# A change to a kernel

A Trainium2 kernel in raw Bass. Each change is traced through the code before it is run; then its result is given, and at the end why.

## The inputs

From the reference program:

~~~python
kernel_name = 'mk_gnn_resnorm_d4_gnn_r32_65c6c1'
~~~

The reference program's inputs, by name, type and shape:

~~~text
x: float32 [3125, 128]
src: int32 [53125]
dst: int32 [53125]
edge_attr_9: float32 [53125, 9]
edge_weight: float32 [53125]
L0_gnn_W_in: float32 [128, 128]
L0_gnn_b_in: float32 [128]
L0_gnn_Wq: float32 [128, 128]
L0_gnn_bq: float32 [128]
L0_gnn_Wk: float32 [128, 128]
L0_gnn_bk: float32 [128]
L0_gnn_Wv: float32 [128, 128]
L0_gnn_bv: float32 [128]
L2_gnn_W: float32 [128, 128]
L2_gnn_att_src: float32 [4, 32]
L2_gnn_att_dst: float32 [4, 32]
L2_gnn_bias: float32 [128]
L2_gnn_gamma: float32 [128]
L2_gnn_beta: float32 [128]
L3_gnn_w0: float32 [32, 1, 32]
L3_gnn_w1: float32 [32, 1, 32]
L3_gnn_w2: float32 [32, 1, 32]
L3_gnn_w3: float32 [32, 1, 32]
L3_gnn_w4: float32 [32, 1, 32]
~~~

## The kernel

This version passes the check below. Parts that the changes do not touch are left out, as marked.

~~~python
import numpy as np
import concourse.bass as bass
from concourse import mybir
from contextlib import ExitStack
F32 = mybir.dt.float32
I32 = mybir.dt.int32
BF16 = mybir.dt.bfloat16
ALU = mybir.AluOpType
ACT = mybir.ActivationFunctionType
AX = mybir.AxisListType.X
P = 128
N = 3125
E = 53125
D = 128
G = 4
GE = G * P
NG = 2 * -(-E // (2 * GE))
EP = NG * GE
TN = -(-N // P)
NC = TN * P
TW = TN + 1
# ... lines 22 to 28 left out
RING = 4
FIRST_FILLS, FILLS = 6, TN + 1
# ... lines 31 to 33 left out
S = 4
T = NG * G // S
R = P // S
# ... lines 37 to 63 left out
def begin(nc, d, c):
    with Stage(nc, "begin") as s:
        names = ("cur", "prv", "src", "src_t", "dst_t", "before_t", "to_node", "from_node", "after", "grow", "trash_i")
        cur, prv, src, src_t, dst_t, before_t, to_node, from_node, after, grow, trash_i = (
            s.sb(name, [P, T * S], I32) for name in names)
# ... lines 69 to 82 left out
        block_ends = s.sb("block_ends", [1, TN], I32)
        below = s.sb("below", [1, TN, NG])
        need_f = s.sb("need_f", [1, TN])
# ... lines 86 to 163 left out
        def _(pe):
            def transpose(q):
# ... lines 166 to 170 left out
                for t in tiles:
                    last = nc.tensor.transpose(p_xt[q % 2][:, t, :], c.x[:, q * Q + t, :], c.ident[:])
                last.then_inc(transposed, 1)
# ... lines 174 to 196 left out
        def _(pool):
# ... lines 198 to 207 left out
            nc.gpsimd.iota(block_ends[:], pattern=[[P, TN]], base=P, channel_multiplier=0).then_inc(iotas, 1)
# ... lines 209 to 213 left out
        def _(dve):
# ... lines 215 to 262 left out
            chain(nc.vector.tensor_scalar(c.first[:], by_slot[:], first_base[:], 1.0, ALU.is_equal, ALU.subtract),
# ... lines 264 to 267 left out
            chain(nc.vector.tensor_scalar(c.first[:], c.first[:], MASK, None, ALU.mult),
# ... lines 269 to 278 left out
            chain(nc.vector.tensor_tensor(below[:], bc(group_bases[:], 1, TN), bc(block_ends[:], 2, NG), ALU.is_lt))
# ... lines 280 to 282 left out
def fill_unit(sp, d, c, n):
    if n >= 2:
        sp.wait_ge(c.fill_done[n % 2], 16 * (n // 2))
        sp.sem_inc(c.filled, 1)
# ... lines 287 to 294 left out
    def __init__(self, s, width, loads, stores, clear, ready, hidden=None):
        self.w_row = s.sb("w_row", [P, width])
        self.width, self.loads, self.stores, self.clear, self.ready, self.hidden = (
            width, loads, stores, clear, ready, hidden)
# ... lines 299 to 309 left out
    table.clear, table.ready = clear, lambda chain: None
# ... lines 311 to 330 left out
    table.clear, table.ready = clear, ready
    return table
def settle(nc, d, c, name, copies, divide=None, inner=None, make_table=None, out=None, scatters=(), clean=(),
           clean_late=(), paired=False):
    with Stage(nc, name) as s:
        Q, two = 4, range(2)
        quads = [(k, min(k + Q, TN)) for k in range(0, TN, Q)]
        QUADS = len(quads)
        LAST = 1 if inner else 0
        y = [s.sb(f"y{k}", [P, Q, D]) for k in range(3)]
        stats = s.sb("stats", [P, TN, 6])
        moments = s.sb("moments", [P, TN, 2])
        std, scale, shift = (s.sb(n, [P, TN]) for n in ("std", "scale", "shift"))
# ... lines 344 to 350 left out
        if inner:
            bias_gamma_beta = s.sb("rows3", [P, 3, D])
            x_beta = s.sb("x_beta", [P, TN, D])
# ... lines 354 to 372 left out
        evens = [sum((min(z, TN) - a + 1) // 2 for a, z in quads[:q]) for q in range(QUADS + 1)]
        odds = [sum((min(z, TN) - a) // 2 for a, z in quads[:q]) for q in range(QUADS + 1)]
        block = s.block()
        @block.sync
        def _(sp):
# ... lines 378 to 380 left out
            if table:
# ... lines 382 to 387 left out
                for q, (a, z) in enumerate(quads):
# ... lines 389 to 397 left out
            if out is not None:
                for q, (a, z) in enumerate(quads):
                    sp.wait_ge(applied, q + 1)
                    if z < TN:
# ... lines 402 to 407 left out
        def _(pool):
            if table:
                first, second = table.clear(c)
                first.then_inc(cleared, 1)
# ... lines 412 to 414 left out
            for g in scatters:
                for half in two:
                    scatter_half(pool, d, c, g, half)
            if inner:
                if not paired:
                    pool.wait_ge(params, 48)
                for a, z in quads:
                    for k in two if paired else ():
                        own = slice(a * P, z * P)
                        nc.gpsimd.tensor_tensor(c.acc[:, k, own], c.acc[:, k, own], c.acc[:, k + 2, own],
# ... lines 425 to 438 left out
        def _(pe):
            def flip(q):
                if not 0 <= q < QUADS:
                    return
                a, z = quads[q]
# ... lines 444 to 451 left out
                for t in range(a, z):
                    for k in range(copies):
                        last = nc.tensor.matmul(p_y[q % 2][:, t - a, :], c.acc[:, k, t * P:(t + 1) * P], c.ident[:],
                                                start=k == 0, stop=k == copies - 1)
                last.then_inc(flipped, 1)
            def transpose(q):
                if not (table and 0 <= q < QUADS):
                    return
                a, z = quads[q]
# ... lines 461 to 463 left out
                for t in range(a, z):
                    last = nc.tensor.transpose(p_xt[q % len(p_xt)][:, t - a, :], c.x[:, t, :], c.ident[:])
                last.then_inc(transposed, 1)
            def multiply(q):
                if not (table and 0 <= q < QUADS):
                    return
                a, z = quads[q]
# ... lines 471 to 491 left out
        def _(act):
            def root(q, n):
                if not 0 <= q < QUADS:
                    return
                a, z = quads[q]
                act.wait_ge(measured[n], q + 1)
                nc.scalar.activation(std[:, a:z], moments[:, a:z, 1], ACT.Sqrt, bias=eps[:]).then_inc(rooted[n], 1)
            def apply(q, n):
                if not 0 <= q < QUADS:
                    return
                a, z = quads[q]
                act.wait_ge(scaled[n], q + 1)
                for t in range(a, z):
                    last = nc.scalar.activation(c.x[:, t, :] if n == LAST else y[q % 3][:, t - a, :], y[q % 3][:, t - a, :],
                                                ACT.Identity, scale=scale[:, t:t + 1], bias=shift[:, t:t + 1])
                last.then_inc(applied if n == LAST else normed, 1)
            def turned(q):
                if not (table and 0 <= q < QUADS):
                    return
                a, z = quads[q]
                act.wait_ge(transposed, q + 1)
                if q >= 2:
                    act.wait_ge(multiplied, quads[q - 2][1])
# ... lines 515 to 518 left out
            def odd_rows(q):
                if not (table and 0 <= q < QUADS):
                    return
                a, z = quads[q]
# ... lines 523 to 537 left out
        def _(dve):
# ... lines 539 to 544 left out
            def measure(q, n):
                a, z = quads[q]
                chain(*[nc.vector.bn_stats(stats[:, t, :], y[q % 3][:, t - a, :]) for t in range(a, z)])
                for t in range(a, z):
                    last = nc.vector.bn_aggr(moments[:, t, :], stats[:, t, :])
                last.then_inc(measured[n], 1)
            def take(q):
                if not 0 <= q < QUADS:
                    return
                a, z = quads[q]
# ... lines 555 to 558 left out
                if divide:
                    chain(nc.vector.tensor_scalar(den[:, 0:size, :], p_den[q % 2][:, 0:size, 0:heads], epsilon, 1.0e-30,
                                                  ALU.add, ALU.max))
                    chain(nc.vector.reciprocal(den[:, 0:size, :], den[:, 0:size, :]))
                    order = "p t d h" if pattern == "(d h)" else "p t h d"
                    by_head = f"p t {pattern} -> {order}"
                    chain(nc.vector.tensor_tensor(
                        out_y[:, 0:size, :].rearrange(by_head, h=heads), bank[:, 0:size, :].rearrange(by_head, h=heads),
                        bc(den[:, 0:size, :], 2 if pattern == "(d h)" else 3, D // heads), ALU.mult))
                    dve.sem_inc(taken, 1)
                    other = bc(bias_gamma_beta[:, 0, :], 1, size) if inner else c.x[:, a:z, :]
                    chain(nc.vector.tensor_tensor(out_y[:, 0:size, :], out_y[:, 0:size, :], other, ALU.add))
                else:
                    chain(nc.vector.tensor_tensor(out_y[:, 0:size, :], bank[:, 0:size, :], c.x[:, a:z, :], ALU.add))
                    dve.sem_inc(taken, 1)
                measure(q, 0)
            def scales(q, n):
                if not 0 <= q < QUADS:
                    return
                a, z = quads[q]
                dve.wait_ge(rooted[n], q + 1)
                chain(nc.vector.reciprocal(scale[:, a:z], std[:, a:z]))
                nc.vector.scalar_tensor_tensor(shift[:, a:z], moments[:, a:z, 0], -1.0, scale[:, a:z], ALU.mult,
                                               ALU.mult).then_inc(scaled[n], 1)
            def regain(q):
                if not 0 <= q < QUADS:
                    return
                a, z = quads[q]
                own = y[q % 3][:, 0:z - a, :]
                dve.wait_ge(normed, q + 1)
                chain(nc.vector.tensor_tensor(own, own, bc(bias_gamma_beta[:, 1, :], 1, z - a), ALU.mult))
                dve.wait_ge(shifted, q + 1)
                chain(nc.vector.tensor_tensor(own, own, x_beta[:, a:z, :], ALU.add))
                measure(q, 1)
            def even_rows(q):
                if not (table and 0 <= q < QUADS):
                    return
                a, z = quads[q]
                if q >= 2:
                    dve.wait_ge(stored[q % 2], 16 * len(table.stores) * (q // 2))
                for t in range(0, z - a, 2):
                    dve.wait_ge(multiplied, a + t + 1)
                    nc.vector.tensor_copy(rows[q % 2][:, t, :], p_rows[0][:]).then_inc(rows_even, 1)
            chain(nc.vector.memset(eps[:], EPS))
            if inner:
                dve.wait_ge(params, 48)
            for i in range(QUADS + LAST + 2):
                take(i)
                if table and i == 1:
                    dve.wait_ge(loaded, 16 * len(table.loads))
                    table.ready(chain)
                    dve.sem_inc(weights, 1)
                if LAST:
                    scales(i - 1, 1)
                else:
                    even_rows(i - 1)
                scales(i, 0)
                if LAST:
                    even_rows(i - 2)
                    regain(i)
            dve.wait_ge(applied, QUADS)
def pipeline(engine, slot, ahead, behind=0):
    assert behind <= RING
    first = 1
    last = (NG - ahead) // RING
    for g in range(-ahead, first * RING):
        slot(g // RING, g % RING)
    with engine.Fori(first, last) as turn:
        for place in range(RING):
            slot(turn, place)
    for g in range(last * RING, NG + behind):
        slot(g // RING, g % RING)
def later(turn, place, k):
    return turn + (place + k) // RING, (place + k) % RING
def read_bases(engine, bases, registers, g):
    engine.reg_load(registers, bases[0:1, bass.ds(g * G, G)])
    return [engine.snap(r, min_val=0, max_val=NC - 1) for r in registers]
def inside(turn, place):
    return not isinstance(turn, int) or 0 <= turn * RING + place < NG
def scattered_by(slot):
    late = FILLS - FIRST_FILLS + 1
    if slot <= late:
# ... lines 641 to 652 stand in the diff
                                c.add[:, g * G + t:g * G + t + 1], None).then_inc(c.scattered[b], 16)
def stream_softmax(nc, d, c, name, H, window, table, V0, scatter):
    dots = H == 8
    WD, TD, HD = window.shape[1], table.shape[1], D // H
    with Stage(nc, name) as s:
        ring, two, streams = range(RING), range(2), range(S)
        brk = s.sb("brk", [P, T * P + 1], BF16)
        win = [s.sb(f"win{b}", [P, S, WD]) for b in ring]
        gat = [s.sb(f"gat{b}", [P, S, TD]) for b in ring]
        away = s.sb("away", [P, S, P])
        pick = [s.sb(f"pick{b}", [P, S, P]) for b in ring]
        pick_t = [s.sb(f"pick_t{b}", [P, S, P]) for b in two]
        gaps = [s.sb(f"gaps{b}", [P, P + 1]) for b in two]
        run = s.sb("run", [P, P])
        top = [s.sb(f"top{b}", [P, P]) for b in two]
        ends = s.sb("ends", [P, 2])
        step_up = s.sb("step_up", [P, 1])
        decay = [s.sb(f"decay{b}", [P, 1]) for b in ring]
        decay_s = s.sb("decay_s", [P, S])
        less = s.sb("less", [P, P])
        prob_t = s.sb("prob_t", [P, P])
        msg = [s.sb(f"msg{b}", [P, S, D]) for b in two]
        spread = s.sb("spread", [P, P])
        ref = s.sb("ref", [R, 3, S])
        late = s.sb("late", [R, 3, S])
        most = s.sb("most", [R, 3])
        factor = s.sb("factor", [R, 3, S])
        p_pick = s.ps("p_pick", [P, S, P])
        p_score = s.ps("p_score", [P, P])
        p_back = s.ps("p_back", [P, P + S])
        p_prob, p_alpha = p_back[:, 0:P].rearrange("p (s r) -> p s r", s=S), p_back[:, P:P + S]
        p_sum = [s.ps(f"p_sum{b}", [P, S, P]) for b in two]
        p_more = [s.ps(f"p_den{b}", [P, P + 3 * G]) for b in two]
        p_den = [p_more[b][:, 0:P] for b in two]
        p_ends = p_score[0:R, 0:2 * S].rearrange("p (s k) -> p s k", s=S)
        p_factor = p_pick[:].rearrange("p s e -> p (s e)")[:, 0:3 * S].rearrange("p (i s) -> p i s", i=3)
        p_own = p_pick[:].rearrange("p s e -> p (s e)")[:, 4 * S:4 * S + 3]
        if dots:
            p_exp = s.ps("p_exp", [P, S, D])
            prod = s.sb("prod", [P, S, D])
            score = [s.sb(f"score{b}", [P, S, R]) for b in two]
            back = [s.sb(f"back{b}", [P, P + S]) for b in two]
            prob = [back[b][:, 0:P].rearrange("p (s r) -> p s r", s=S) for b in two]
        else:
            raw = [s.sb(f"raw{b}", [P, P]) for b in two]
            prob = [s.sb(f"prob{b}", [P, S, R]) for b in ring]
            alpha = [s.sb(f"alpha{b}", [P, S]) for b in ring]
            score = s.sb("score", [P, P])
        if scatter:
            p_add = [p_more[b][:, P:].rearrange("p (t k) -> p t k", t=G) for b in two]
            key_row = [s.sb(f"key_row{b}", [P, GE]) for b in ring]
            earlier = s.sb("earlier", [P, GE])
            same = [s.sb(f"same{t}", [P, (t + 1) * P], BF16) for t in range(G)]
            repeats = s.sb("repeats", [P, G])
            to_f = s.sb("to_f", [P, G])
            keyed = [s.sem(f"keyed{b}") for b in ring]
            same_ready, chosen, added, targets, sums = (s.sem(n) for n in (
                "same_ready", "chosen", "added", "targets", "sums"))
        ready = [s.sem(f"ready{b}") for b in ring]
        gathered = [s.sem(f"gathered{b}") for b in ring]
        brk_in = [s.sem(f"brk_in{k}") for k in two]
        (passed, began, gapped, awayed, picked, flipped, evacuated, expanded, multiplied, scored, turned, ran, topped,
         risen, rested, lowered, decayed, masked, exped, returned, copied, probs, messages, summed,
         done) = (s.sem(n) for n in (
             "passed", "began", "gapped", "awayed", "picked", "flipped", "evacuated", "expanded", "multiplied", "scored",
             "turned", "ran", "topped", "risen", "rested", "lowered", "decayed", "masked", "exped", "returned",
             "copied", "probs", "messages", "summed", "done"))
        joined, asked, given, chained, fetched = (s.sem(n) for n in ("joined", "asked", "given", "chained", "fetched"))
        EARLY = 8
        STARTS = 3 + (2 if dots else 0) + (2 if scatter else 0)
        pattern = "p t (d h) -> p t d h" if dots else "p t (h d) -> p t h d"
        block = s.block()
        def waiting(engine):
            def wait(counter, turn, b, n=1, steps=1):
                engine.wait_ge(counter, turn * (RING * steps) + (b * steps + n))
            return wait
        def at_least(turn, b, n):
            return not isinstance(turn, int) or turn * RING + b >= n
        @block.sync
        def _(sp):
            def load(turn, b):
                g = turn * RING + b
                if not (isinstance(turn, int) and turn == 0):
# ... lines 736 to 738 left out
                if scatter:
                    if not (isinstance(turn, int) and turn == 0):
# ... lines 741 to 757 left out
            if scatter:
                for n in (FILLS, FILLS + 1):
                    sp.wait_ge(c.fill_done[n % 2], 16 * (n // 2))
                    sp.sem_inc(c.filled, 1)
# ... lines 762 to 765 left out
        def _(pool):
            AHEAD = 3
            issued = 0
            for g in range(-AHEAD, NG):
                ahead, b = g + AHEAD, (g + AHEAD) % RING
                if ahead < NG:
                    if ahead >= RING:
                        pool.wait_ge(messages, ahead - RING + 1)
                    pool.sem_inc(passed, 1)
# ... lines 775 to 779 left out
                while scatter and issued < scattered_by(g):
                    part, half = issued // 2, issued % 2
                    if half == 0:
# ... lines 783 to 785 left out
                    scatter_half(pool, d, c, part, half)
                    issued += 1
        @block.scalar
        def _(act):
# ... lines 790 to 807 left out
            def given_back(turn, b):
# ... lines 809 to 819 left out
                for t in streams:
                    last = nc.scalar.activation(prob[b][:, t, :], p_prob[:, t, :], ACT.Identity,
                                                scale=c.count[:, bass.ds((turn * RING + b) * S + t, 1)])
                last.then_inc(probs, 1)
# ... lines 824 to 840 left out
            def gap(turn, b):
                if isinstance(turn, int) and turn * RING + b == 0:
                    act.wait_ge(brk_in[0], S * 16)
                elif not (isinstance(turn, int) and (turn * RING + b + 1) * P < EARLY * P + 1):
# ... lines 845 to 858 left out
        def _(dve):
# ... lines 860 to 874 left out
            def target(turn, b):
                wait(chosen, turn, b)
                own = bass.ds((turn * RING + b) * G, G)
                nc.vector.tensor_tensor(c.to[:, own], to_f[:], c.trash[:, own], ALU.add).then_inc(targets, 1)
# ... lines 879 to 912 left out
            def first_top(turn, b):
                if at_least(turn, b, 1):
                    wait(rested, turn, b, 0)
                nc.vector.scalar_tensor_tensor(ends[:, 0:1], top[b % 2][:, 0:1],
                                               c.first[:, bass.ds(turn * RING + b, 1)], ends[:, 0:1],
# ... lines 918 to 939 left out
            def accumulate(turn, b):
# ... lines 941 to 947 left out
                for t in streams:
                    at = c.acc[:, t, bass.ds(bases[t], P)]
                    nc.vector.scalar_tensor_tensor(at, at, kept[:, t:t + 1], p_sum[b % 2][:, t, :], ALU.mult,
                                                   ALU.add).then_inc(done, 1)
                for t in streams:
                    own = slice(t * R, (t + 1) * R)
                    at = c.den[own, bass.ds(bases[t], P)]
                    nc.vector.scalar_tensor_tensor(at, at, decay[b][own, :], p_den[b % 2][own, :], ALU.mult,
# ... lines 956 to 1002 left out
            dve.sem_inc(asked, 1)
# ... lines 1004 to 1007 left out
            for i in range(3):
                at = [c.acc[:, t, bass.ds(borders[i + 1], 1)] for t in streams]
                own = c.den[:, bass.ds(borders[i + 1], 1)]
                chain(*[nc.vector.tensor_tensor(at[t], at[t], p_factor[:, i, t:t + 1], ALU.mult) for t in streams],
                      nc.vector.tensor_tensor(own, own, p_own[:, i:i + 1], ALU.mult))
        @block.tensor
        def _(pe):
            wait = waiting(pe)
            def flip(turn, b):
# ... lines 1017 to 1019 left out
                for t in streams:
                    last = nc.tensor.transpose(p_pick[:, t, :], pick[b][:, t, :], c.ident[:])
                last.then_inc(flipped, 1)
            def expand(turn, b):
# ... lines 1024 to 1027 left out
                for t in streams:
                    last = nc.tensor.matmul(p_exp[:, t, :], pick_t[b % 2][:, t, :], win[b][:, t, :], start=True,
                                            stop=True)
                last.then_inc(expanded, 1)
# ... lines 1032 to 1037 left out
            def sum_scores(turn, b):
# ... lines 1039 to 1046 left out
                for t in streams:
                    last = nc.tensor.matmul(p_score[t * R:(t + 1) * R, :], win[b][:, t, :], pick_t[b % 2][:, t, :],
                                            start=False, stop=True)
                last.then_inc(turned, 1)
            def add_weights(turn, b):
# ... lines 1052 to 1054 left out
                for t in range(G):
                    for u in range(t, G):
                        last = nc.tensor.matmul(p_add[b % 2][:, t, :], same[u][:, t * P:(t + 1) * P],
                                                c.w_parts[:, bass.ds((turn * RING + b) * G + u, 1), :],
                                                start=u == t, stop=u == G - 1)
                last.then_inc(added, 1)
# ... lines 1061 to 1068 left out
            def sum_up(turn, b):
# ... lines 1070 to 1076 left out
                for t in streams:
                    last = nc.tensor.matmul(p_den[b % 2][t * R:(t + 1) * R, :], prob[b % len(prob)][:, t, :], pick[b][:, t, :],
                                            start=True, stop=True)
                last.then_inc(summed, 1)
            if dots:
                order = [(1, turn_scores), (2, expand), (0, sum_up), (2, add_weights if scatter else None), (3, flip),
                         (1, give_back)]
            else:
                order = [(2, sum_scores), (3, flip), (1, give_back), (0, sum_up)]
            def slot(turn, b):
                for k, stage in order:
                    if stage and inside(*later(turn, b, k)):
                        stage(*later(turn, b, k))
            pe.wait_ge(began, STARTS)
            pipeline(pe, slot, 3)
            pe.wait_ge(chained, 1)
            pe.wait_ge(lowered, NG)
            for t in streams:
                last = nc.tensor.matmul(p_ends[:, t, :], c.ident[:, t * R:(t + 1) * R], ends[:], start=True, stop=True)
            last.then_inc(joined, 1)
            pe.wait_ge(given, 1)
            nc.tensor.matmul(p_factor, spread[0:R, :], factor[:], start=True, stop=True)
            for t in streams:
                last = nc.tensor.matmul(p_own[t * R:(t + 1) * R, :], c.ident[0:R, 0:R], factor[:, :, t], start=True,
                                        stop=True)
            last.then_inc(joined, 1)
def propagate(nc, d, c, scatters):
    SLOTS, KEEP = 3, 6
    TAIL, HALF, EXTRA = TN - 1, P // 2, TN
    order = list(range(12)) + [TAIL] + list(range(12, TAIL))
    BANK, CH = 512, 448
    chunks = [(k, min(k + CH, N)) for k in range(0, N, CH)]
    wide = [(k, min(k + BANK, N)) for k in range(0, N, BANK)]
    pieces = [(k * CH, NC if k == len(chunks) - 1 else k * CH + CH) for k in range(len(chunks))]
    assert (TAIL - KEEP) % SLOTS == 0 and N - TAIL * P <= HALF and len(chunks) == len(wide)
    assert NC - pieces[-1][0] <= BANK
    pairs = len(chunks) // 2
    spare = 2 * pairs * CH
    with Stage(nc, "prop") as s:
        kept = [s.sb(f"kept{k}", [P, NC])[:] for k in range(KEEP - 2)] + [c.acc[:, 3, 0:NC], c.den[:, 0:NC]]
        tail = s.sb("tail", [P, (pairs + 1) * CH])
        ring = [s.sb(f"ring{k}", [P, NC]) for k in range(SLOTS)]
        h_cross = s.sb("h_cross", [NG, D])
        extra, whole = ring[0][0:NG, :], ring[1][0:NG, :]
        h = c.acc[:, 2, 0:NC].rearrange("p (t f) -> p t f", f=D)
        ht, x01 = c.acc[:, 0, 0:NC], c.acc[:, 1, 0:NC]
        p_h = s.ps("p_h", [P, len(chunks) * BANK])
        p_chunk = [p_h[:, n * BANK:n * BANK + z - a] for n, (a, z) in enumerate(chunks)]
        p_t = s.ps("p_t", [P, 4, P])
        p_fold = p_t[:].rearrange("p t e -> p (t e)")
        x_flipped, x01_ready, h_ready, evacuated, block_done, flipped, tail_in = (
            s.sem(n) for n in ("x_flipped", "x01_ready", "h_ready", "evacuated", "block_done", "flipped", "tail_in"))
        x_stored, h_crossed, extra_in, gathered, folded, added, scattered = (
            s.sem(n) for n in ("x_stored", "h_crossed", "extra_in", "gathered", "folded", "added", "scattered"))
        kept_in = [s.sem(f"kept_in{k}") for k in range(KEEP)]
        landed = [s.sem(f"landed{k}") for k in range(SLOTS)]
        used = [s.sem(f"used{k}") for k in range(SLOTS)]
        block = s.block()
        turns = (TAIL - KEEP) // SLOTS
        quads = [(k, min(k + 4, TN)) for k in range(0, TN, 4)]
        SOON = len(quads) - 3
        back = list(range(SOON, len(quads))) + list(range(SOON))
        A = d.A[0:NC * NC].rearrange("(k p r) -> k p r", k=TN, p=P)
        half_rows = d.A[0:TRASH].rearrange("(n r) -> n r", r=NC // 2)
        halves = [slice(k * (NC // 2), (k + 1) * (NC // 2)) for k in range(2)]
        @block.sync
        def _(sp):
            def load_kept(k):
                sp.dma_start(kept[k], A[k]).then_inc(kept_in[k], 16)
            def load_tail():
                by_pair = A[TAIL][0:HALF, 0:spare].rearrange("p (j o r) -> o p j r", o=2, r=CH)
                for o in range(2):
                    sp.dma_start(tail[o * HALF:(o + 1) * HALF, 0:pairs * CH].rearrange("p (j r) -> p j r", r=CH),
                                 by_pair[o]).then_inc(tail_in, 16)
                sp.dma_start(tail[0:HALF, pairs * CH:pairs * CH + N - spare],
                             A[TAIL][0:HALF, spare:N]).then_inc(tail_in, 16)
            def load_ring(i, k):
                slot, turn = (k - KEEP) % SLOTS, (k - KEEP) // SLOTS
                sp.wait_ge(used[slot], i * turns + (turn + 1))
                sp.dma_start(ring[slot][:], A[k]).then_inc(landed[slot], 16)
# ... lines 1157 to 1178 stand in the diff
                    load_ring(i, k)
        @block.gpsimd
        def _(pool):
            for g in scatters:
                for half in range(2):
                    scatter_half(pool, d, c, g, half)
# ... lines 1185 to 1193 stand in the diff
                                        bass.IndirectOffsetOnAxis(ap=c.halves[:, k:k + 1],
                                                                  axis=0)).then_inc(gathered, 16)
            pool.wait_ge(added, len(pieces))
            for k in range(2):
                pool.indirect_dma_start(half_rows, bass.IndirectOffsetOnAxis(ap=c.halves[:, k:k + 1], axis=0),
                                        whole[:, halves[k]], None).then_inc(scattered, 16)
            pool.wait_ge(scattered, 32)
        @block.tensor
        def _(pe):
            def flip_back(i, q):
                a, z = quads[q]
                needs = min(q + 2, len(chunks))
                before = back.index(q)
                if q >= SOON:
                    pe.wait_ge(evacuated, i * len(chunks) + needs)
                else:
                    pe.wait_ge(evacuated, (i + 1) * len(chunks) + needs)
                pe.wait_ge(h_ready, i * len(quads) + (SOON + before))
                for t in range(a, z):
# ... lines 1213 to 1224 stand in the diff
                    rows = kept[k]
                else:
                    slot, turn = (k - KEEP) % SLOTS, (k - KEEP) // SLOTS
                    pe.wait_ge(landed[slot], (i * turns + (turn + 1)) * 16)
                    rows = ring[slot][:]
                if k % 4 == 0:
                    pe.wait_ge(h_ready, i * len(quads) + (k // 4 + 1))
                for n, (a, z) in enumerate(chunks):
                    if k == 0:
                        pe.wait_ge(evacuated, i * len(chunks) + (n + 1))
                    last = nc.tensor.matmul(p_chunk[n], h[:, k, :], rows[:, a:z], start=k == 0, stop=ends)
                    if k == 0 and n in (1, 3, 5):
                        flip_back(i, SOON + n // 2)
                    if ends:
                        last.then_inc(block_done, 1)
                        if n >= 3:
                            flip_back(i, n - 3)
                if k >= KEEP and not ends:
                    last.then_inc(used[slot], 1)
                elif ends:
                    pe.wait_ge(block_done, (i + 1) * len(chunks))
                    pe.sem_inc(used[slot], 1)
            for a, z in quads:
                for t in range(a, z):
                    last = nc.tensor.transpose(p_h[:, t * P:(t + 1) * P], c.x[:, t, :], c.ident[:])
                last.then_inc(x_flipped, 1)
# ... lines 1251 to 1257 stand in the diff
                if n:
# ... lines 1259 to 1265 stand in the diff
            with pe.Fori(1, STEPS) as i:
                for k in order:
                    if k == TAIL:
                        tail_block(i)
                    else:
                        row_block(i, k, k == TAIL - 1)
        @block.vector
        def _(dve):
            def evacuate(i, n):
                a, z = chunks[n]
                dve.wait_ge(block_done, i * len(chunks) + (n + 1))
                if z == N:
                    own = slice(TAIL * P, N)
                    nc.vector.scalar_tensor_tensor(ht[:, TAIL * P + HALF:N + HALF], p_chunk[n][:, TAIL * P - a:N - a],
                                                   1.0 - ALPHA, x01[:, own], ALU.mult, ALU.add)
                nc.vector.scalar_tensor_tensor(ht[:, a:z], p_chunk[n], 1.0 - ALPHA, x01[:, a:z], ALU.mult,
                                               ALU.add).then_inc(evacuated, 1)
            nc.vector.memset(ht[:, N:TAIL * P + HALF], 0.0)
            nc.vector.memset(ht[:, N + HALF:NC], 0.0)
            for q, (a, z) in enumerate(wide):
                dve.wait_ge(x_flipped, q + 1)
                nc.vector.tensor_scalar(x01[:, a:z], p_h[:, a:z], ALPHA, None, ALU.mult).then_inc(x01_ready, 1)
                if q >= SOON:
                    nc.vector.tensor_copy(ht[:, a:z], p_h[:, a:z]).then_inc(x01_ready, 1)
                if z == N:
                    nc.vector.tensor_copy(ht[:, a + HALF:z + HALF], p_h[:, a:z]).then_inc(x01_ready, 1)
            dve.sem_inc(evacuated, len(chunks))
            dve.wait_ge(gathered, 32)
# ... lines 1294 to 1299 stand in the diff
                    evacuate(i, n)
        @block.scalar
        def _(act):
            for a, z in quads[0:SOON]:
                nc.scalar.copy(h[:, a:z, :], c.x[:, a:z, :]).then_inc(h_ready, 1)
            with act.Fori(0, STEPS) as i:
                for n, q in enumerate(back):
                    a, z = quads[q]
                    act.wait_ge(flipped, i * len(quads) + (n + 1))
                    nc.scalar.copy(h[:, a:z, :], p_t[:, 0:z - a, :]).then_inc(h_ready, 1)
def tensor_edges(nc, d, c):
    a, b6, c6 = 10 ** -0.5, 30 ** -0.5, 2 * 30 ** -0.5
    with Stage(nc, "tp") as s:
        ring, two = range(RING), range(2)
        NT = NG * G
        attr = s.sb("attr", [P, NT, 9])
        mat = s.sb("mat", [P, NT, 3, 3])
        gat = [s.sb(f"gat{b}", [P, G, TPW]) for b in ring]
        away = s.sb("away", [P, GE])
        pick = [s.sb(f"pick{b}", [P, G, P]) for b in ring]
        msg = [s.sb(f"msg{b}", [P, G, 5, P]) for b in two]
        p_sum = [s.ps(f"p_sum{b}", [P, G, P]) for b in two]
        attr_in, passed, chained, awayed, picked, messages, summed, done = (
            s.sem(n) for n in ("attr_in", "passed", "chained", "awayed", "picked", "messages", "summed", "done"))
        gathered = [s.sem(f"gathered{b}") for b in ring]
        block = s.block()
        @block.sync
        def _(sp):
            sp.dma_start(attr[:], d.attr).then_inc(attr_in, 16)
            sp.wait_ge(attr_in, 16)
        @block.gpsimd
        def _(pool):
            for g in range(NG):
                b = g % RING
                if g >= RING:
                    pool.wait_ge(messages, (g - RING + 1) * 6)
                pool.sem_inc(passed, 1)
                for t in range(G):
                    pool.indirect_dma_start(
                        gat[b][:, t, :], None, d.tp_rows,
                        bass.IndirectOffsetOnAxis(ap=c.index[:, g * G + t:g * G + t + 1],
                                                  axis=0)).then_inc(gathered[b], 16)
        @block.scalar
        def _(act):
            def slot(turn, b):
                turn, b = later(turn, b, 2)
                if not inside(turn, b):
                    return
                g = turn * RING + b
                for t in range(G):
                    nc.scalar.activation(away[:, t * P:(t + 1) * P], c.iota[:], ACT.Abs,
                                         bias=c.back[:, bass.ds(g * G + t, 1)]).then_inc(awayed, 1)
                act.wait_ge(awayed, (g + 1) * G)
                if not (isinstance(turn, int) and turn == 0):
                    act.wait_ge(summed, turn * RING + (b - RING + 1))
                nc.scalar.activation(pick[b][:], away[:].rearrange("p (t e) -> p t e", t=G), ACT.Relu,
                                     scale=-1.0, bias=1.0).then_inc(picked, 1)
                act.wait_ge(picked, g + 1)
            pipeline(act, slot, 2)
        @block.vector
        def _(dve):
            count = [0]
            def chain(instruction):
                count[0] += 1
                instruction.then_inc(chained, 1)
                dve.wait_ge(chained, count[0])
            def message(turn, b):
                g = turn * RING + b
                dve.wait_ge(gathered[b], (turn + 1) * (G * 16))
                y = attr[:, bass.ds(g * G, G), :]
                m = mat[:, bass.ds(g * G, G), :, :]
                row, o = gat[b], msg[b % 2]
                nc.vector.tensor_tensor(o[:, :, 0, :], row[:, :, 0:D], bc(y[:, :, 0], 2, D),
                                        ALU.mult).then_inc(messages, 1)
                nc.vector.tensor_tensor(o[:, :, 1, U:].rearrange("p t (w k) -> p t w k", k=3),
                                        bc(row[:, :, D:D + U], 3, 3), bc(y[:, :, 1:4], 2, U),
                                        ALU.mult).then_inc(messages, 1)
                nc.vector.tensor_tensor(o[:, :, 1:4, 0:U],
                                        row[:, :, D + U:D + 4 * U].rearrange("p t (j w) -> p t j w", j=3),
                                        bc(y[:, :, 1:4], 3, U), ALU.mult).then_inc(messages, 1)
# ... lines 1380 to 1384 left out
            def accumulate(turn, b):
# ... lines 1386 to 1388 left out
                for t in range(S):
                    if t > 1:
                        dve.wait_ge(done, g * S + (t - 1))
                    elif t == 0 and not (isinstance(g, int) and g == 0):
                        dve.wait_ge(done, g * S)
                    at = c.acc[:, t % 2, bass.ds(bases[t], P)]
                    nc.vector.tensor_tensor(at, at, p_sum[b % 2][:, t, :], ALU.add).then_inc(done, 1)
# ... lines 1396 to 1411 left out
        def _(pe):
            def slot(turn, b):
# ... lines 1414 to 1416 left out
                if not (isinstance(g, int) and g < 2):
                    pe.wait_ge(done, turn * (RING * G) + (b - 1) * G)
                for t in range(G):
                    for k in range(5):
                        last = nc.tensor.matmul(p_sum[b % 2][:, t, :], msg[b % 2][:, t, k, :], pick[b][:, t, :],
                                                start=k == 0, stop=k == 4)
                last.then_inc(summed, 1)
# ... lines 1424 to 1437 left out
        self.after = args["after"]
# ... lines 1439 to 1457 left out
def build(nc, args, out):
# ... lines 1459 to 1470 left out
    with Stage(nc, "all") as s:
# ... lines 1472 to 1478 left out
        c.first = s.sb("first", [P, T])
# ... lines 1480 to 1485 left out
        c.need = s.sb("need", [1, TN], I32)
# ... lines 1487 to 1492 left out
        with Stage(nc, "matrix") as matrix:
            c.to, c.add = matrix.sb("to", [P, NG * G], I32), matrix.sb("add", [P, NG * G])
            c.scattered = [matrix.sem(f"scattered{b}") for b in range(RING)]
            c.landed = matrix.sem("landed")
# ... lines 1497 to 1523 left out
    after = np.concatenate([dst[1:], np.full(1, NC, np.int32)])
# ... lines 1525 to 1555 left out
~~~

## The check

Each version is built for the chip and then run in the instruction-level simulator with its race detector on. The run must end, and the outputs must be finite and agree with the reference within bounds. A version can fail by a data race, a semaphore race, a deadlock, NaN or inf, wrong values, a read of memory that it has not written, or a refusal by the build. The simulator fills memory that was never written with NaN and refuses most reads of bytes that still belong to an earlier tile.

## Change 1, to the kernel above

~~~diff
--- before.py
+++ after.py
@@ -641,12 +641,14 @@
         return 2 * ((slot + RING - 1) // RING)
     begun = 2 * ((late + RING - 1) // RING)
     return begun + (2 * BESIDE_GATHERS - begun) * (slot - late) // (NG - 1 - late)
+LAG = 2
+def land(pool, c, g):
+    pool.wait_ge(c.scattered[g % RING], (g // RING + 1) * (G * 16))
+    pool.sem_inc(c.landed, 1)
 def scatter_half(pool, d, c, g, half):
     b = g % RING
-    if half == 0:
-        if g >= RING:
-            pool.wait_ge(c.scattered[b], g // RING * (G * 16))
-            pool.sem_inc(c.landed, 1)
+    if half == 0 and g >= LAG:
+        land(pool, c, g - LAG)
     for t in (2 * half, 2 * half + 1):
         pool.indirect_dma_start(d.A.rearrange("(n o) -> n o", o=1),
                                 bass.IndirectOffsetOnAxis(ap=c.to[:, g * G + t:g * G + t + 1], axis=0),
@@ -1157,22 +1159,21 @@
             sp.dma_start(d.x_rows.rearrange("(t p) f -> p t f", p=P), c.x[:, 0:TN, :]).then_inc(x_stored, 16)
             for k in range(SLOTS):
                 sp.sem_inc(used[k], 1)
-            for k in range(TN):
+            for k in range(TAIL):
                 sp.wait_ge(c.landed, sp.value_load(c.need[0:1, k:k + 1], min_val=1, max_val=NG))
                 if k < KEEP:
                     load_kept(k)
                 elif k < TAIL:
                     load_ring(0, k)
-                else:
-                    load_tail()
             sp.wait_ge(c.landed, NG)
             sp.wait_ge(used[0], turns + 1)
             sp.dma_start(extra, d.A[NC * NC:TRASH].rearrange("(p r) -> p r", p=NG)).then_inc(extra_in, 16)
+            load_tail()
             sp.wait_ge(x_stored, 16)
             sp.wait_ge(scattered, 32)
-            sp.wait_ge(block_done, len(chunks))
             for k in range(KEEP):
                 load_kept(k)
+            sp.wait_ge(block_done, len(chunks))
             load_tail()
             with sp.Fori(1, STEPS) as i:
                 for k in range(KEEP, TAIL):
@@ -1185,9 +1186,8 @@
             pool.wait_ge(x_stored, 16)
             pool.indirect_dma_start(h_cross[:], None, d.x_rows,
                                     bass.IndirectOffsetOnAxis(ap=c.crossing[:], axis=0)).then_inc(h_crossed, 16)
-            for g in range(NG - RING, NG):
-                pool.wait_ge(c.scattered[g % RING], (g // RING + 1) * (G * 16))
-                pool.sem_inc(c.landed, 1)
+            for g in range(NG - LAG, NG):
+                land(pool, c, g)
             pool.wait_ge(used[1], turns + 1)
             for k in range(2):
                 pool.indirect_dma_start(whole[:, halves[k]], None, half_rows,
@@ -1213,12 +1213,15 @@
                     last = nc.tensor.transpose(p_t[:, t - a, :], ht[:, t * P:(t + 1) * P], c.ident[:])
                 last.then_inc(flipped, 1)
             def tail_block(i):
-                pe.wait_ge(tail_in, 48 if isinstance(i, int) else 96)
+                first = isinstance(i, int)
+                pe.wait_ge(tail_in, 48 if first else 96)
                 pe.wait_ge(h_ready, i * len(quads) + len(quads))
                 for n, (a, z) in enumerate(chunks):
                     own = slice(n % 2 * HALF, (n % 2 + 1) * HALF)
                     at = n // 2 * CH
-                    nc.tensor.matmul(p_chunk[n], h[own, TAIL, :], tail[own, at:at + z - a], start=False, stop=False)
+                    last = nc.tensor.matmul(p_chunk[n], h[own, TAIL, :], tail[own, at:at + z - a], start=False, stop=first)
+                    if first:
+                        last.then_inc(block_done, 1)
             def row_block(i, k, ends):
                 if k < KEEP:
                     pe.wait_ge(kept_in[k], 16 if isinstance(i, int) else 32)
@@ -1251,7 +1254,7 @@
             pe.wait_ge(x01_ready, len(wide) + 4)
             for k in range(TAIL):
                 row_block(0, k, False)
-            tail_block(0)
+            pe.wait_ge(h_ready, len(quads))
             pe.wait_ge(extra_in, 16)
             pe.wait_ge(h_crossed, 16)
             for n, ((a, z), (b, e)) in enumerate(zip(chunks, pieces)):
@@ -1259,7 +1262,8 @@
                     pe.wait_ge(added, n)
                 nc.tensor.matmul(p_fold[0:NG, 0:e - b], c.same_row[:], extra[:, b:e], start=True,
                                  stop=True).then_inc(folded, 1)
-                nc.tensor.matmul(p_chunk[n], h_cross[:], extra[:, a:z], start=False, stop=True).then_inc(block_done, 1)
+                nc.tensor.matmul(p_chunk[n], h_cross[:], extra[:, a:z], start=False, stop=False)
+            tail_block(0)
             pe.wait_ge(added, len(pieces))
             for q in range(SOON):
                 flip_back(0, q)
@@ -1294,6 +1298,7 @@
             for n, (a, z) in enumerate(pieces):
                 dve.wait_ge(folded, n + 1)
                 nc.vector.tensor_tensor(whole[:, a:z], whole[:, a:z], p_fold[0:NG, 0:z - a], ALU.add).then_inc(added, 1)
+            for n in range(len(chunks)):
                 evacuate(0, n)
             with dve.Fori(1, STEPS) as i:
                 for n in range(len(chunks)):
~~~

### Trace

1. The diff, hunk by hunk.
 - `scatter_half`: a new `land(pool, c, g)` waits `c.scattered[g % RING]` and adds 1 to `c.landed`. It is called for g-2 before group g, where the old code acted for g-4.
 - `sp` in `propagate`: the first pass loops over `range(TAIL)`. The first `load_tail()` (reads DRAM `A[TAIL]`, writes `tail`, `tail_in`) moves behind the load of `extra` (`ring[0]`). The reload of `kept` moves ahead of `wait_ge(block_done, len(chunks))`.
 - `pool`: the last `LAG` groups are landed through `land`.
 - `tail_block`: for int i it sets `stop=True` and increments `block_done`.
 - PE: `tail_block(0)` moves behind the fold and cross loop, a wait on `h_ready` takes its place, and the cross matmul loses its stop and its increment.
 - DVE: `evacuate(0, n)` moves out of the fold loop into its own.

2. Numbers. E=53125 and GE=512 give NG = 2*ceil(53125/1024) = 104. TN=25, TAIL=24, NC=3200. `chunks` has 7 entries, the last 2688..3125. `pieces` has 7, the last 2688..3200 (512 wide, one bank). `quads` has 7, SOON=4, turns=(24-6)/3=6, pairs=3, spare=2688.

3. Does `landed` still count each group once? g=0 and 1 land nothing, g=2 lands 0, g=103 lands 101, and the final loop lands 102 and 103: 104 in all, equal to the `sp.wait_ge(c.landed, NG)`. Group 0 waits scattered[0]>=64 and group 4 waits for 128. Group 4 is issued after group 2 has landed, which follows group 0's landing at g=2. So no increment of group g+4 can meet the wait for group g. Each wait asks for the full 4*16 of all four DMAs, which the Trainium skill's DMA page requires, and both halves of g-2 are issued before g. No cycle: the awaited DMAs are already issued. Landing is in order, so `need` keeps its meaning.

4. The new `h_ready` wait. The fold writes `p_fold`, which is `p_t`; ACT reads `p_t` in `nc.scalar.copy(h[:, a:z, :], p_t...)`. ACT adds 4 for quads 0..3, then 3 for quads 4, 5, 6, flipped inside `row_block(0, 0, ...)`. `pe.wait_ge(h_ready, len(quads))` is 7, so all reads of `p_t` are over before the first fold. This replaces the wait that left with `tail_block(0)`.

5. PSUM accumulation. Row blocks open each `p_chunk[n]` with start at k=0; cross and then tail add with start=False. Each chunk has its own 512-column bank, `p_t` is the eighth. The tail's 64-row matmul n lands in bank n, seven matmuls behind the 104-row cross matmul of that bank. The DVE reads bank n in `evacuate(0, n)` only after `block_done >= n+1`, and PE then writes only later banks. `block_done` gets 7 in step 0, so the expected i*7+n+1 for i=1 still holds. In the loop `first` is False, so nothing is counted twice.

6. Can DVE and PE block each other? PE fold n waits `added >= n`; DVE add n waits `folded >= n+1`. After 7 rounds PE runs the tail, DVE waits for `block_done` 1..7. Then `flip_back(0, 0)` waits evacuated >= 7+2, which DVE supplies. `tail_in` comes from `sp`, whose tail load stands before its wait on `scattered`. No cycle. `used[0] >= 7` is 1 plus six increments from row blocks 6, 9, ..., 21.

7. Does the early `kept` reload overwrite data still being read? `sp.wait_ge(scattered, 32)` rests on `pool.wait_ge(added, 7)`, that on `folded` 7, and the fold matmuls follow every `row_block(0, k)` in PE order. The skill's TensorE page states that matmuls complete in program order. The readers of `kept` are done. `tail_block(0)` reads only `h` (`c.acc[:, 2]`) and `tail`, not `c.acc[:, 3]` or `c.den`.

8. Does the second `load_tail()` or `load_ring(1, k)` strike too early? Both stand behind `sp.wait_ge(block_done, len(chunks))`, now the seven tail matmuls, later than fold and cross. Their reads of `tail`, `extra` and `h_cross` are finished. The tail matmuls cannot meet 48 from a mix of loads, since the second load is issued only after they end.

9. Who orders the first tail load against writers of DRAM `A`? Its source is `A[TAIL]`, rows 3072..3199. Scatters before it are covered by `landed >= NG`. A later writer exists: `pool.indirect_dma_start(half_rows, ...ap=c.halves[:, k:k + 1]..., whole[:, halves[k]], None).then_inc(scattered, 16)`, with `half_rows` over `d.A[0:TRASH]`, which includes block 24.
 Before the change, PE waited `tail_in >= 48` in `tail_block(0)` ahead of the first fold, so the read was over before `folded`, `added` and this scatter. After the change the scatter's chain is: `added >= 7`, from `folded` 1..7 and `gathered`, from `extra_in`, `h_crossed`, `h_ready`, `used[1]`. None of these includes `tail_in`.

10. Is there an order by the queue? `sp` issues the load of `extra`, increments `extra_in` on it, then issues the three tail DMAs. `extra_in >= 16` says nothing of DMAs issued afterwards. The skill's DMA page says that completion is not FIFO and that nothing orders DMAs across engines except the completion semaphore. The only `tail_in` wait is in `tail_block(0)`, behind the folds; PE can finish the folds, and Pool start its scatter, with the tail load still in flight.

11. Do the bytes really meet? `whole` is gathered from and returned to the rows named by `c.halves`, for nodes crossing group boundaries. The setup of `c.halves` is left out. Edges average 17 a node, so nodes 3072..3124 own about 900 edges, nearly two groups, and a group boundary (near edge 52736) falls inside them. A crossing row in block 24 is therefore likely. A late tail read would take the folded value, and the cross matmul has already added the same share, so the race is harmful in value too.

12. Other reads of `A` in the first pass: row blocks 0..23 are consumed by PE under `kept_in` and `landed` before the fold, so they stay ordered. The `kept` reload and second tail load stand behind `scattered >= 32`. Only the first tail load is exposed.

13. Weighing. Counts, banks and deadlock close. The unordered pair is the read of `A[TAIL]` against Pool's indirect write-back into `half_rows`. In time the tail load probably ends before seven fold rounds do, so values may well come out right; a detector that follows semaphores should report it if it resolves the indirect rows in DRAM. The forecast is a data race, with some doubt over the unprinted indices.

Verdict before the run: it fails with a data race (chance of passing: 30 in 100).

### Result

The version failed with a data race.

~~~text
RaceCondition: Single-core race (core 0)
WRITE(scratch_A) without proper synchronization with prior op READ(scratch_A) that updates prop_tail_in to 16, but this WRITE only waited on prop_tail_in >= 0 since its last clear or decrement (112 increments before that are not counted). Both are SDMA packets (numbered per (queue, engine) ring, over the whole run, in the order their producers registered them): prior is packets on HWDGE queue of SP (qSPDynamicHW) engines 0,1,2,3,4,5,6,7,8,9,10,11,12,13,14,15 (#617 on engine 0); current is packet #835 on SWDGE queue 0 (qPoolDynamic) engine 15: different DMA queues, and nothing but a waited sema [cut]
Prior Instruction I-7477 :  SP DMACopy out=[dt.float32@prop_tail_set:[[1792, 64], [448, 3], [1, 448]]] in=[dt.float32@scratch_A_set+9830400:[[3200, 64], [896, 3], [1, 448]]] queue=qSPDynamicHW mode=Copy oob_is_err=True cce_op=AluOpType.bypass single_packet=False ant_dge_precooked=False  update:S[prop_tail_in]+=16
Current Instruction I-7961 :  PL DMACopy out=[dt.float32@scratch_A_set:[[1600, 6608], [1, 1600]]] in=[dt.float32@prop_ring1_set:[[3200, 104], [1, 1600]], dt.int32@all_halves_set:[[2, 104], [1, 1]], R[Pool_last_index_7959]] queue=qPoolDynamic mode=Copy oob_is_err=True cce_op=AluOpType.bypass single_packet=False ant_dge_precooked=False  update:S[prop_scattered]+=16
~~~

## Trying a fix

Steps 9 and 10 found it: I-7477 is the first of three moved `load_tail()` reads, I-7961 Pool's write-back into `half_rows`, and "tail_in >= 0" is Pool's missing wait. A repair must give Pool all 48 before that write; waiting there keeps the late load.

~~~diff
--- before.py
+++ after.py
@@ -1195,4 +1195,5 @@
                                                                   axis=0)).then_inc(gathered, 16)
             pool.wait_ge(added, len(pieces))
+            pool.wait_ge(tail_in, 48)
             for k in range(2):
                 pool.indirect_dma_start(half_rows, bass.IndirectOffsetOnAxis(ap=c.halves[:, k:k + 1], axis=0),
~~~

The wait for 48 covers all three tail reads, so both writes to `half_rows` follow them. The second `load_tail()` stands behind `scattered >= 32`, hence its increments come after this wait and cannot race with it. No cycle arises: `sp` issues the first tail load before it waits on `scattered`. The remaining risk is another fault hidden behind the first, perhaps around the earlier `kept` reload, whose printed ordering closes. Chance of passing: 88 in 100.

The patched version passed the check.

The run confirms that the order is enough for the check; the patched version was not run on a chip. The patch cures the fault: Pool waits for all three tail reads, and `sp` starts that load without waiting for the write-back. It gives up the overlap of the first tail load with the write-back, which was the fault, and with the reload of `kept`, which stands behind `scattered >= 32`. The change's other hunks stay, though no run tested one alone.

## Why change 1 failed

The rule that decides the case stands in the Trainium skill's DMA page: between DMAs on different queues, only a waited completion semaphore gives an order. Before the change, the wait for 48 in `tail_block(0)` ahead of the first fold carried it to Pool through `folded` and `added`.

A chip has no such order either. Whether values are damaged there is not established.

The trace in hindsight. The forecast of a data race was right. Steps 9 and 10 decided it: the chain to Pool's write-back lost `tail_in`, and the `extra_in` wait says nothing of DMAs issued later. Step 5's "seven matmuls behind" counts only the matmuls into `p_chunk`: with the folds between them, tail matmul n comes 13 - n matmuls after the cross matmul of its bank, which is seven only for n = 6. Step 10's "The only `tail_in` wait is in `tail_block(0)`" holds for step 0 alone, since the loop's `tail_block(i)` waits for 96; that does not touch the verdict. Step 9 gives the source as rows 3072..3199, but `load_tail` reads only `A[TAIL][0:HALF]`, rows 3072..3135; nodes 3072..3124 lie inside these, so the verdict stands here too. Step 11 rested on left-out lines: the setup of `c.halves` and the edge layout are not printed, so its "crossing row in block 24 is therefore likely" was an estimate. The result settles the doubt in step 13 whether the detector reports this pair, but not whether values would have differed. The trace named no second fault, and the run of the patched version showed none.

To carry over. When a consumer that waits for a DMA load is moved behind other work, check which later writers of that load's DRAM source were ordered only through that wait, and whether the writer's own chain still contains the load's full completion count.
